# Whole-tile edge loads and one-hot builds for tiles from the third on, with the edge-load semaphores regrouped by parity

A Trainium2 kernel in raw Bass, reviewed for correctness before it was run.

## The reference

~~~python
import numpy as np
import jax
import jax.numpy as jnp
def _softmax(x, axis=-1):
    return jax.nn.softmax(x, axis=axis)
def _gelu(x):
    return jax.nn.gelu(x, approximate=True)
def _silu(x):
    return jax.nn.silu(x)
def _sigmoid(x):
    return jax.nn.sigmoid(x)
def _layernorm(x, axis=-1, eps=1e-05):
    m = jnp.mean(x, axis=axis, keepdims=True)
    v = jnp.var(x, axis=axis, keepdims=True)
    return (x - m) / jnp.sqrt(v + eps)
def _scatter_add(tgt, idx, src, axis=0):
    return tgt.at[idx].add(src)
def _segment_sum(src, seg, n):
    return jax.ops.segment_sum(src, seg, n)
kernel_name = 'mk_gnn_preln_d1_gnn_r8_f48694'
def setup_inputs(seed: int=0):
    np.random.seed(seed)
    _w = jnp.asarray
    def _rec_inputs():
        import jax
        import jax.numpy as jnp
        _gk = jax.random.key(seed)
        x = -0.0003713 + 1 * jax.random.normal(jax.random.fold_in(_gk, 1), (12500, 128), jnp.float32)
        src = jax.random.randint(jax.random.fold_in(_gk, 2), (200000,), 0, 12500, jnp.int32)
        dst = jax.random.randint(jax.random.fold_in(_gk, 3), (200000,), 0, 12500, jnp.int32)
        _o = jnp.argsort(dst, stable=True)
        src = src[_o]
        dst = dst[_o]
        edge_attr_48 = -4.21973e-05 + 0.999841 * jax.random.normal(jax.random.fold_in(_gk, 11), (200000, 48), jnp.float32)
        return (x, src, dst, edge_attr_48)
    x, src, dst, edge_attr_48 = _rec_inputs()
    def _L0_gnn_setup():
        import jax, jax.numpy as jnp
        import numpy as np
        N_NODES = 12500
        N_EDGES = 200000
        NODE_DIM = 128
        EDGE_DIM = 48
        HID = 256
        OUT_DIM = 128
        IN_DIM = NODE_DIM + EDGE_DIM
        key = jax.random.key(seed)
        ks = jax.random.split(key, 10)
        def glorot(k, fan_in, fan_out):
            s = (6.0 / (fan_in + fan_out)) ** 0.5
            return jax.random.uniform(k, (fan_in, fan_out), jnp.float32, -s, s)
        return {'x': jax.random.normal(ks[0], (N_NODES, NODE_DIM), jnp.float32), 'edge_attr': jax.random.normal(ks[1], (N_EDGES, EDGE_DIM), jnp.float32), 'edge_index': jax.random.randint(ks[2], (2, N_EDGES), 0, N_NODES, jnp.int64), 'W1': glorot(ks[3], IN_DIM, HID), 'b1': jnp.zeros((HID,), jnp.float32), 'W2': glorot(ks[4], HID, HID), 'b2': jnp.zeros((HID,), jnp.float32), 'W3': glorot(ks[5], HID, OUT_DIM), 'b3': jnp.zeros((OUT_DIM,), jnp.float32)}
    _L0_gnn_all = _L0_gnn_setup()
    _L0_gnn_in = {k: v for k, v in _L0_gnn_all.items() if k in ('W1', 'b1', 'W2', 'b2', 'W3', 'b3')}
    del _L0_gnn_all
    return {'x': x, 'src': src, 'dst': dst, 'edge_attr_48': edge_attr_48, 'L0_gnn_W1': _L0_gnn_in['W1'], 'L0_gnn_b1': _L0_gnn_in['b1'], 'L0_gnn_W2': _L0_gnn_in['W2'], 'L0_gnn_b2': _L0_gnn_in['b2'], 'L0_gnn_W3': _L0_gnn_in['W3'], 'L0_gnn_b3': _L0_gnn_in['b3']}
def reference(x, src, dst, edge_attr_48, L0_gnn_W1, L0_gnn_b1, L0_gnn_W2, L0_gnn_b2, L0_gnn_W3, L0_gnn_b3):
    import jax
    import jax.numpy as jnp
    def _L0_gnn_ref(x, edge_attr, edge_index, W1, b1, W2, b2, W3, b3):
        import jax, jax.numpy as jnp
        import numpy as np
        N_NODES = 12500
        N_EDGES = 200000
        NODE_DIM = 128
        EDGE_DIM = 48
        HID = 256
        OUT_DIM = 128
        IN_DIM = NODE_DIM + EDGE_DIM
        r_idx = edge_index[1]
        agg_edge = jax.ops.segment_sum(edge_attr, r_idx, num_segments=N_NODES)
        collected = jnp.concatenate([x, agg_edge], axis=1)
        h = jax.nn.silu(collected @ W1 + b1)
        h = jax.nn.silu(h @ W2 + b2)
        delta_u = h @ W3 + b3
        new_u = x[:, -OUT_DIM:] + delta_u
        x_ = jnp.concatenate([x[:, :-OUT_DIM], new_u], axis=-1)
        return x_
    edge_index = jnp.stack([src, dst])
    h = jnp.maximum(_layernorm(x, axis=-1), 0.0)
    x = x + _L0_gnn_ref(h, edge_attr_48, edge_index, L0_gnn_W1, L0_gnn_b1, L0_gnn_W2, L0_gnn_b2, L0_gnn_W3, L0_gnn_b3)
    return x
_drawn_inputs = setup_inputs
def setup_inputs(seed=0):
    import zlib
    import numpy as np
    out = dict(_drawn_inputs(seed))
    spreads = {'L0_gnn_b1': (0.0, 0.273), 'L0_gnn_b2': (0.0, 0.1), 'L0_gnn_b3': (0.0, 0.1)}
    factors = {}
    for name, (base, spread) in spreads.items():
        noise = np.random.default_rng([zlib.crc32(name.encode()), seed]).standard_normal(out[name].shape)
        drawn = base * np.exp(spread * noise) if base else spread * noise
        out[name] = jnp.asarray(drawn.astype(out[name].dtype))
    for name, factor in factors.items():
        out[name] = (out[name] * factor).astype(out[name].dtype)
    return out
~~~

## The kernel before

This version passed the check below.

Parts that the change does not touch are left out, as marked.

~~~python
from contextlib import ExitStack
import concourse.bass as bass
from concourse import mybir
ALU = mybir.AluOpType
ACT = mybir.ActivationFunctionType
AX = mybir.AxisListType
F32 = mybir.dt.float32
F32R = mybir.dt.float32r
I32 = mybir.dt.int32
def gnn_kernel(nc, x, dst, edge_attr, W1, b1, W2, b2, W3, b3, out):
    N, D = x.shape
    E, ED = edge_attr.shape
    HID = W1.shape[1]
    P = 128
    M = HID // P
    EPS = 1e-5
    PER = 4
    GROUP = P * PER
    NG = -(-E // GROUP)
    TAIL_P = (E - (NG - 1) * GROUP) // PER
    NPG = GROUP * N // E
    GPT = 14
    HALF = GPT // 2
    TILE = NPG * GPT
    TP = TILE // PER
    NT = -(-N // TILE)
    LAST_P = (N - (NT - 1) * TILE) // PER
    BANK = 512
    OVER = BANK - TILE
    WINDOW = 42
    REACH = (WINDOW - 1) / 2
    EARLY = 3
    SLACK = EARLY * NPG
    ROWS = 4
    FULL_ROWS = NG // P
    LAST_G = NG - FULL_ROWS * P
    FAR = float(1 << 20)
    ROW2 = 64
    MAGIC = 1.5 * 2.0 ** 23
    assert N * GROUP == NPG * E and E % PER == 0 and N % PER == 0
    SLOT = 16
    PAIRS = GPT // 2
    STAGED = PAIRS * WINDOW
    assert WINDOW <= OVER and FULL_ROWS == ROWS - 1
    LOOP_FIRST, LOOP_END = 4, 22
    WARM0, WARM1 = 10, 6
    STEPS = NT + 2
    def groups_of(i, half):
        g0 = i * GPT + half * HALF if isinstance(i, int) else 0
        n = min(HALF, NG - g0)
# ... lines 51 to 53 left out
    with ExitStack() as ctx:
        def sb(name, shape, dt=F32):
            return ctx.enter_context(nc.sbuf_tensor(name, shape, dt))
        def ps(name, shape, dt=F32):
            return ctx.enter_context(nc.psum_tensor(name, shape, dt))
        def sem(name):
            return ctx.enter_context(nc.semaphore(name))
# ... lines 61 to 94 left out
        POOL_ZEROS = 2 * TILE
        ACT_ZEROS = (POOL_ZEROS, 14 * TILE, 25 * TILE, NT * TILE + OVER)
# ... lines 97 to 134 left out
        def rows_turned(c, banks=row_banks):
            return banks[c][:, 0:PER * (P if c < FULL_ROWS else LAST_G)].rearrange("p (j r) -> p j r", j=PER)
        s_weights = sem("weights_loaded")
        s_const = sem("const_loaded")
# ... lines 139 to 146 left out
        s_off0 = sem("first_offsets_ready")
        s_small = sem("small_ready")
        s_smallT = sem("small_transposed")
        s_off = sem("offsets_ready")
        s_relrow = sem("rel_rows_ready")
        s_relT = sem("rel_transposed")
        s_rel = sem("rel_ready")
        s_gen_rows = sem("general_rows")
        s_gen_relT = sem("general_transposed")
        s_gen_raw = sem("general_edges_loaded")
        s_gen_onehot = sem("general_onehot")
        s_gen_sum = sem("general_summed")
        s_gen_chain = sem("general_chain")
        s_carry0 = sem("carry_zeroed")
        s_carry0_act = sem("carry_zeroed_by_act")
        s_edges = [sem(f"edges_loaded{k}") for k in range(4)]
        s_onehot = sem("onehot_ready")
        s_summed = sem("half_summed")
        s_stage_clear = sem("stage_clear")
        s_staged = sem("sums_staged")
        s_placed = sem("batch_placed")
        s_closed = sem("bank_closed")
        s_clear = sem("bank_clear")
        s_agg = sem("agg_ready")
        s_agg_hi = sem("agg_hi_ready")
        s_agg_lo = sem("agg_lo_ready")
        s_w_hi = sem("weights_hi_ready")
        s_w_lo = sem("weights_lo_ready")
        s_carried = sem("overhang_carried")
        s_x = [sem(f"x_loaded{k}") for k in range(2)]
        s_stats = sem("stats_ready")
# ... lines 178 to 196 left out
        block = ctx.enter_context(nc.Block())
        def wait(eng, s, count):
            if isinstance(count, int) and count <= 0:
                return
            eng.wait_ge(s, count)
# ... lines 202 to 209 left out
        def where_invalid(eng, engine_type, body):
            eng.wait_ge(s_off, 1)
            _, (flag,) = nc.values_load_multi_w_load_instructions(
                any_invalid[0:1, 0:1], engines=[engine_type], min_val=0, max_val=NG,
                skip_runtime_bounds_check_because="it counts groups")
            with eng.If(flag):
                body()
        def has(i, lag, count):
            return not isinstance(i, int) or 0 <= i - lag < count
        def slot_turn(i, parity):
            return (i - parity) // 2 + 1
        @block.sync
        def _(sp):
            rows = dst[0:FULL_ROWS * P * GROUP].rearrange("(c r e) -> r c e", r=P, e=GROUP)
            d0 = FULL_ROWS * P * GROUP
            n = TAIL_P * PER
            last_rows = dst[d0:d0 + (LAST_G - 1) * GROUP].rearrange("(r e) -> r e", e=GROUP)
            def load_edges(i, parity, half):
                n, full = groups_of(i, half)
                slot = 2 * parity + half
                wait(sp, s_summed, 2 * (i - 2) + half + 1)
                e0 = (i * GPT + half * HALF) * GROUP
                sp.dma_start(raw[:, slot, 0:full].rearrange("p g j d -> p g (j d)"),
                             edge_attr[bass.ds(e0, full * GROUP), :].rearrange(
                                 "(g p j) d -> p g (j d)", p=P, j=PER)).then_inc(s_edges[slot], 16)
                if full < n:
                    sp.dma_start(raw[0:TAIL_P, slot, full].rearrange("p j d -> p (j d)"),
                                 edge_attr[E - TAIL_P * PER:E, :].rearrange(
                                     "(p j) d -> p (j d)", j=PER)).then_inc(s_edges[slot], 16)
            def load_x(t, parity):
                wait(sp, s_plain, t - 1)
                np_ = nodes_p(t)
                of = x[bass.ds(t * TILE, np_ * PER), :].rearrange("(q p) d -> p q d", q=PER)
                for a, b in ([(0, TP)] if np_ == TP else [(0, 96), (96, np_)]):
                    sp.dma_start(x_t[a:b, parity], of[a:b]).then_inc(s_x[parity], 16)
            def store(t, parity):
                sp.wait_ge(s_out, t + 1)
                np_ = nodes_p(t)
                to = out[bass.ds(t * TILE, np_ * PER), :].rearrange("(q p) d -> p q d", q=PER)
                for a, b in ([(0, TP)] if np_ == TP else [(0, 96), (96, np_)]):
                    sp.dma_start(to[a:b], out_t[a:b, parity]).then_inc(s_stored[parity], 16)
            sp.dma_start(first_i[:, 0:FULL_ROWS], rows[:, :, 0], allow_slow_non_contiguous=True).then_inc(s_first, 16)
            sp.dma_start(dst_rows[:, 0, :], rows[:, 0, :]).then_inc(s_dst0, 16)
            sp.dma_start(first_i[0:LAST_G - 1, FULL_ROWS:ROWS], last_rows[:, 0:1],
                         allow_slow_non_contiguous=True).then_inc(s_first, 16)
            sp.dma_start(first_i[LAST_G - 1:LAST_G, FULL_ROWS:ROWS],
                         dst[E - n:E - n + 1].rearrange("(r e) -> r e", r=1)).then_inc(s_first, 16)
            load_edges(0, 0, 0)
            sp.dma_start(dst_rows[:, 1:FULL_ROWS, :], rows[:, 1:FULL_ROWS, :]).then_inc(s_dst, 16)
            sp.dma_start(dst_rows[0:LAST_G - 1, FULL_ROWS, :], last_rows).then_inc(s_dst, 16)
            sp.dma_start(dst_rows[LAST_G - 1:LAST_G, FULL_ROWS, 0:n],
                         dst[E - n:E].rearrange("(r e) -> r e", r=1)).then_inc(s_dst, 16)
            sp.dma_start(dst_rows[LAST_G - 1:LAST_G, FULL_ROWS, n:GROUP],
                         dst[E - (GROUP - n):E].rearrange("(r e) -> r e", r=1)).then_inc(s_dst, 16)
            load_edges(0, 0, 1)
            load_x(0, 0)
            load_edges(1, 1, 0)
            sp.dma_start(w2_in, W2.rearrange("(m p) n -> p m n", p=P)).then_inc(s_weights, 16)
            sp.dma_start(w1x_in, W1[0:D, :]).then_inc(s_weights, 16)
            for a in (0, ROW2):
                sp.dma_start(w1e_in[a:a + ED, :], W1[D:D + ED, :]).then_inc(s_weights, 16)
            load_edges(1, 1, 1)
            sp.dma_start(b1c[:, :], b1.rearrange("(m p) -> p m", p=P), allow_slow_non_contiguous=True).then_inc(s_const, 16)
            sp.dma_start(b2c[:, :], b2.rearrange("(m p) -> p m", p=P), allow_slow_non_contiguous=True).then_inc(s_const, 16)
            sp.dma_start(b3r[:, :], b3.rearrange("(r n) -> r n", r=1).broadcast_to([P, D])).then_inc(s_const, 16)
            sp.dma_start(w3[:, :, :], W3.rearrange("(m p) n -> p m n", p=P)).then_inc(s_const, 16)
            load_x(1, 1)
            for t in (2, 3):
                for half in range(2):
                    load_edges(t, t % 2, half)
            def general_loads():
                def load(gr, rows):
                    sp.dma_start(gen_raw[0:rows].rearrange("p j d -> p (j d)"),
                                 edge_attr[bass.ds(gr * GROUP, rows * PER), :].rearrange(
                                     "(p j) d -> p (j d)", j=PER)).then_inc(s_gen_raw, 16)
                load(0, P)
                with sp.Fori(1, NG - 1) as gr:
                    sp.wait_ge(s_gen_sum, gr * NT)
                    load(gr, P)
                sp.wait_ge(s_gen_sum, (NG - 1) * NT)
                load(NG - 1, TAIL_P)
            where_invalid(sp, mybir.EngineType.SP, general_loads)
            def step(i, parity):
                if has(i, -1, NT):
                    load_x(i + 1, 1 - parity)
                for half in range(2):
                    if has(i, -3, NT):
                        load_edges(i + 3, 1 - parity, half)
                if has(i, 2, NT):
                    store(i - 2, parity)
            pipeline(sp, step)
            sp.wait_ge(s_stored[0], 16 * (NT // 2))
            sp.wait_ge(s_stored[1], 16 * (NT // 2 + 1))
        WEIGHTS, CONSTS = 16 * 4, 16 * 4
        @block.gpsimd
        def _(pool):
            pool.iota(window_i[:, :], pattern=[[1, WINDOW]], base=0, channel_multiplier=0).then_inc(s_pool_const, 1)
            pool.iota(centre_i[:, :], pattern=[[NPG * P, ROWS]], base=0,
                      channel_multiplier=NPG).then_inc(s_pool_const, 1)
            pool.memset(zeros[:, :], 0.0).then_inc(s_pool_const, 1)
            pool.memset(ones, 1.0).then_inc(s_pool_const, 1)
            pool.wait_ge(s_pool_const, 4)
            pool.affine_select(out=ident[:, :], in_=ones, compare_op=ALU.is_equal, fill=0.0, base=0,
                               pattern=[[-1, P]], channel_multiplier=1).then_inc(s_pool_const, 1)
            pool.memset(one[:, :], 1.0).then_inc(s_pool_const, 1)
# ... lines 315 to 319 left out
            def rstd_of(i, parity):
                np_ = nodes_p(i)
                pool.wait_ge(s_eps, i + 1)
                wait(pool, s_xn, i - 1)
                wait(pool, s_nmr, i - 1)
                pool.tensor_tensor(rstd[0:np_, parity], vareps[0:np_, :], minus_half[0:np_, :],
                                   ALU.pow).then_inc(s_rstd, 1)
            def step(i, parity):
                if has(i, -1, NT):
                    rstd_of(i + 1, 1 - parity)
            pool.wait_ge(s_pool_const, 7)
# ... lines 331 to 335 left out
        def _(act):
            def clear_bank(k):
                act.activation(agg_ps[0:ED, k, :], zeros[0:ED, :].broadcast_to([ED, BANK]),
                               ACT.Copy).then_inc(s_clear, 1)
            act.wait_ge(s_pool_const, 3)
            act.activation(silu_try[:, :], zeros[:, :], ACT.Silu)
            def clear_carry(k):
                a, b = ACT_ZEROS[k:k + 2]
                act.activation(agg_carry[:, a:b], zeros[0:ED, :].broadcast_to([ED, b - a]),
                               ACT.Copy).then_inc(s_carry0_act, 1)
            def rel_of(c):
                n = P if c < FULL_ROWS else LAST_G
                act.wait_ge(s_relT, c + 1)
                act.activation(rel[:, c * P:c * P + n, :], rows_turned(c).rearrange("p j r -> p r j"),
                               ACT.Copy).then_inc(s_rel, 1)
            def stage_sums(t, parity):
                act.wait_ge(s_summed, 2 * t + 2)
                if not isinstance(t, int) or t > 1:
                    act.wait_ge(s_placed, t)
                act.activation(staged[:, parity].rearrange("d k w -> d (k w)"), stage[0:ROW2 + ED, 0:STAGED],
                               ACT.Copy).then_inc(s_staged, 1)
            act.activation(stage[:, :], zeros[:, :].broadcast_to([P, BANK]), ACT.Copy).then_inc(s_stage_clear, 1)
            for k in range(2):
                clear_bank(k)
# ... lines 360 to 372 left out
            def normalize(i, parity):
                np_ = nodes_p(i)
                act.wait_ge(s_x[parity], 16 * slot_turn(i, parity) + (16 if np_ != TP else 0))
                act.wait_ge(s_nmr, i + 1)
                wait(act, s_tp, i - 1)
                wait(act, s_plain, i - 1)
                for q in range(PER):
                    ln = act.activation(xn[0:np_, parity, q, :], x_t[0:np_, parity, q, :], ACT.Identity,
                                        bias=nmr[0:np_, parity, q:q + 1], scale=rstd[0:np_, parity, q:q + 1])
                ln.then_inc(s_xn, 1)
            def relu(t):
                n = PER * nodes_p(t)
                act.wait_ge(s_tp, t + 1)
                wait(act, s_z1, M * t)
                act.activation(hT_hi[:, 0:n], tp[:, 0:n], ACT.Relu).then_inc(s_hT, 1)
            def split_agg(t):
                n = PER * nodes_p(t)
                act.wait_ge(s_agg, t + 1)
                wait(act, s_z1, M * t)
                act.activation(agg_hilo[0:ED, 0:n], agg[:, 0:n], ACT.Copy).then_inc(s_agg_hi, 1)
            def activate2(t):
                n = PER * nodes_p(t)
                for m in range(M):
                    act.wait_ge(s_z2, M * t + m + 1)
                    wait(act, s_z3, t)
                    act.activation(h2[:, m, 0:n], z[:, m, 0:n], ACT.Silu,
                                   bias=b2c[:, m:m + 1]).then_inc(s_h2, 1)
            def activate1(t):
                n = PER * nodes_p(t)
                for m in range(M):
                    act.wait_ge(s_z1, M * t + m + 1)
                    wait(act, s_h1_lo, M * (t - 1) + m + 1)
                    act.activation(h1[:, m, 0:n], z[:, m, 0:n], ACT.Silu,
                                   bias=b1c[:, m:m + 1]).then_inc(s_h1, 1)
                    act.wait_ge(s_h1, M * t + m + 1)
                    wait(act, s_z2, M * t)
                    act.activation(h1_hi[:, m, 0:n], h1[:, m, 0:n], ACT.Copy).then_inc(s_h1_hi, 1)
            def step(i, parity):
# ... lines 411 to 431 left out
        def _(dve):
# ... lines 433 to 463 left out
            def rows_of(c):
                r = P if c < FULL_ROWS else LAST_G
                dve.tensor_scalar(rel_rows[0:r, c, :], dst_rows[0:r, c, :], g["middle"][0:r, c:c + 1], None,
                                  ALU.subtract).then_inc(s_relrow, 1)
# ... lines 468 to 491 left out
            def load_stats(i, parity):
                np_ = nodes_p(i)
                dve.wait_ge(s_x[parity], 16 * slot_turn(i, parity) + (16 if np_ != TP else 0))
                wait(dve, s_eps, i)
                wait(dve, s_nmr, i - 1)
                for q in range(PER):
                    st = dve.bn_stats(stats[0:np_, q, :], x_t[0:np_, parity, q, :])
                st.then_inc(s_stats, 1)
            def aggregate_stats(i, parity):
# ... lines 501 to 504 left out
                dve.wait_ge(s_mv, i + 1)
                wait(dve, s_rstd, i)
                dve.tensor_scalar(vareps[0:np_, :], meanvar[0:np_, parity, :, 1], EPS, None,
                                  ALU.add).then_inc(s_eps, 1)
            def shift_of_norm(i, parity):
                np_ = nodes_p(i)
                dve.wait_ge(s_rstd, i + 1)
                wait(dve, s_xn, i - 1)
                dve.scalar_tensor_tensor(nmr[0:np_, parity], meanvar[0:np_, parity, :, 0], -1.0,
                                         rstd[0:np_, parity], ALU.mult, ALU.mult).then_inc(s_nmr, 1)
            def onehot_of(i, parity, half):
                n, _ = groups_of(i, half)
                slot = 2 * parity + half
                cols = rel[:, :, :].rearrange("p g j -> p (g j)")[
                    :, bass.ds((i * GPT + half * HALF) * PER, n * PER)]
                return dve.tensor_tensor(onehot[:, slot, 0:n * PER, :],
                                         window[:, :].unsqueeze(1).broadcast_to([P, n * PER, WINDOW]),
                                         cols.unsqueeze(2).broadcast_to([P, n * PER, WINDOW]), ALU.is_equal)
            def make_onehot(i, parity, half):
                wait(dve, s_summed, 2 * (i - 2) + half + 1)
                onehot_of(i, parity, half).then_inc(s_onehot, 1)
            def weights_lo():
                dve.wait_ge(s_w_hi, 4)
                dve.wait_ge(s_pool_zero, 4)
                for lo, whole, hi in (
                        (w2_lo[:, :, :].rearrange("p m n -> p (m n)"), w2_in.rearrange("p m n -> p (m n)"),
                         w2_hi[:, :, :].rearrange("p m n -> p (m n)")),
                        (w1x_lo[:, :], w1x_in, w1x_hi[:, :]),
                        (w1e_lo[0:ED, :], w1e_in[0:ED, :], w1e_hi[0:ED, :])):
                    dve.tensor_tensor(lo, whole, hi.bitcast(F32), ALU.subtract).then_inc(s_w_lo, 1)
            dve.wait_ge(s_small0T, 1)
            place_row = z3[0:1, :, :].rearrange("p q d -> p (q d)")
            def offsets_into(b, first, last, many=1):
                g0 = b * GPT - EARLY + first
                into = offset_row[:, b * SLOT:(b + many) * SLOT].rearrange("p (b k) -> p b k", k=SLOT)[:, :, first:last]
                return dve.tensor_copy(into, place_row[:, g0:g0 + many * (last - first)].rearrange(
                    "p (b k) -> p b k", b=many))
            FULL0 = (P + EARLY) // GPT
            REST0 = (P + EARLY) % GPT
            offsets_into(0, EARLY, GPT)
            offsets_into(1, 0, GPT, FULL0 - 1)
            offsets_into(FULL0, 0, REST0).then_inc(s_off0, 1)
            dve.wait_ge(s_rel, 1)
            make_onehot(0, 0, 0)
            make_onehot(0, 0, 1)
            dve.wait_ge(s_dst, 64)
            for c in range(1, ROWS):
# ... lines 552 to 558 left out
            dve.tensor_tensor(g["placed"][:, 1:ROWS], g["chosen"][:, 1:ROWS], g["at_centre"][:, 1:ROWS],
                              ALU.add).then_inc(s_small, 1)
            make_onehot(1, 1, 0)
            load_stats(0, 0)
            dve.wait_ge(s_stats, 1)
            aggregate_stats(0, 0)
            make_onehot(1, 1, 1)
            shift_of_norm(0, 0)
            dve.wait_ge(s_smallT, 1)
            offsets_into(FULL0, REST0, GPT)
            offsets_into(FULL0 + 1, 0, GPT, NT - 2 - FULL0)
            offsets_into(NT - 1, 0, NG + EARLY - (NT - 1) * GPT)
            dve.tensor_reduce(any_invalid[:, :], invalid_sum, AX.X, ALU.max).then_inc(s_off, 1)
            weights_lo()
            dve.wait_ge(s_rel, ROWS)
            load_stats(1, 1)
            dve.wait_ge(s_stats, 2)
            aggregate_stats(1, 1)
            for half in range(2):
                make_onehot(2, 0, half)
            shift_of_norm(1, 1)
            def general_path():
                chain = [0]
                def step_of(ins):
                    chain[0] += 1
                    ins.then_inc(s_gen_chain, 1)
                    dve.wait_ge(s_gen_chain, chain[0])
                def turn(rounds, into, shift, sign):
                    for c in range(ROWS):
                        r = P if c < FULL_ROWS else LAST_G
                        dve.tensor_scalar(rel_rows[0:r, c, :], dst_rows[0:r, c, :], shift[0:r, c:c + 1], None,
                                          sign).then_inc(s_gen_rows, 1)
                    dve.wait_ge(s_gen_relT, ROWS * (rounds + 1))
                    for c in range(ROWS):
                        r = P if c < FULL_ROWS else LAST_G
                        ins = dve.tensor_copy(into[:, c * P:c * P + r, :],
                                              rows_turned(c, gen_row_banks).rearrange("p j r -> p r j"))
                    step_of(ins)
                dve.wait_ge(s_relT, ROWS)
                step_of(dve.tensor_scalar(g["ok1"][:, :], g["valid"][:, :], FAR, None, ALU.mult))
                step_of(dve.scalar_tensor_tensor(g["shift"][:, :], g["invalid"][:, :], FAR, g["middle"][:, :],
                                                 ALU.mult, ALU.add))
                dve.wait_ge(s_pool_zero, 4)
                step_of(dve.tensor_copy(tile_cols, tile_i))
                dve.wait_ge(s_carry0, 1)
                dve.wait_ge(s_carry0_act, len(ACT_ZEROS) - 1)
                turn(0, gen_rel, g["ok1"], ALU.add)
                dve.wait_ge(s_onehot, 6)
                turn(1, rel, g["shift"], ALU.subtract)
                dve.wait_ge(s_summed, 4)
                before = chain[0]
                def group(gr):
                    dve.tensor_copy(gen_cols[:, :], gen_rel[:, bass.ds(gr, 1), :].rearrange(
                        "p g j -> p (g j)")).then_inc(s_gen_chain, 1)
                    with dve.Fori(0, NT) as n:
                        dve.wait_ge(s_gen_chain, gr * (2 * NT + 1) + 2 * n + 1 + before)
                        for j in range(PER):
                            ins = dve.tensor_scalar(gen_onehot[:, j, :], tile_cols[:, :], gen_cols[:, j:j + 1], None,
                                                    ALU.is_equal)
                        ins.then_inc(s_gen_onehot, 1)
                        dve.wait_ge(s_gen_sum, gr * NT + n + 1)
                        into = agg_carry[0:ED, bass.ds(n * TILE, TILE)]
                        dve.tensor_tensor(into, z3[0:ED, :, :].rearrange("p q d -> p (q d)")[:, 0:TILE], into,
                                          ALU.add).then_inc(s_gen_chain, 1)
# ... lines 623 to 629 left out
            def carry_over(t, parity):
                n = PER * nodes_p(t)
                if isinstance(t, int) and t == NT - 1:
                    dve.wait_ge(s_placed, NT)
                else:
                    dve.wait_ge(s_closed, t + 1)
                dve.wait_ge(s_carry0, 1)
                dve.wait_ge(s_carry0_act, len(ACT_ZEROS) - 1)
                wait(dve, s_carried, t)
                wait(dve, s_agg_lo, t)
                dve.tensor_tensor(agg[:, 0:n], agg_ps[0:ED, parity, 0:n],
                                  agg_carry[:, bass.ds(t * TILE, n)], ALU.add).then_inc(s_agg, 1)
                if has(t, 0, NT - 1):
                    over = agg_carry[:, bass.ds((t + 1) * TILE, OVER)]
                    dve.tensor_tensor(over, agg_ps[0:ED, parity, TILE:BANK], over,
                                      ALU.add).then_inc(s_carried, 1)
# ... lines 646 to 650 left out
            def relu_lo(t):
                n = PER * nodes_p(t)
                dve.wait_ge(s_hT, t + 1)
                wait(dve, s_z1, M * t)
                dve.scalar_tensor_tensor(hT_lo[:, 0:n], tp[:, 0:n], 0.0, hT_hi[:, 0:n].bitcast(F32),
                                         ALU.max, ALU.subtract).then_inc(s_hT_lo, 1)
            def h1_lo_part(t, m):
                n = PER * nodes_p(t)
                dve.wait_ge(s_h1_hi, M * t + m + 1)
                wait(dve, s_z2, M * t)
                dve.tensor_tensor(h1_lo[:, m, 0:n], h1[:, m, 0:n], h1_hi[:, m, 0:n].bitcast(F32),
                                  ALU.subtract).then_inc(s_h1_lo, 1)
            def add_x(t, parity):
                np_ = nodes_p(t)
                dve.wait_ge(s_xn, t + 1)
                wait(dve, s_out, t - 1)
                dve.scalar_tensor_tensor(resid[0:np_, parity].rearrange("p q d -> p (q d)"),
                                         xn[0:np_, parity].rearrange("p q d -> p (q d)"), 0.0,
                                         x_t[0:np_, parity].rearrange("p q d -> p (q d)"),
                                         ALU.max, ALU.add).then_inc(s_plain, 1)
            def add_b3(t, parity):
                np_ = nodes_p(t)
                dve.wait_ge(s_plain, t + 1)
                if isinstance(t, int) and t == 0:
                    dve.wait_ge(s_const, CONSTS)
                dve.tensor_tensor(resid[0:np_, parity], resid[0:np_, parity],
                                  b3r[0:np_, :].unsqueeze(1).broadcast_to([np_, PER, D]),
                                  ALU.add).then_inc(s_resid, 1)
            def finish(t, parity):
                np_ = nodes_p(t)
                dve.wait_ge(s_z3, t + 1)
                dve.wait_ge(s_resid, t + 1)
                wait(dve, s_stored[parity], 16 * (slot_turn(t, parity) - 1))
                dve.tensor_tensor(out_t[0:np_, parity], z3[0:np_, :, :], resid[0:np_, parity],
                                  ALU.add).then_inc(s_out, 1)
            def step(i, parity):
                if has(i, 1, NT):
                    add_x(i - 1, 1 - parity)
                    carry_over(i - 1, 1 - parity)
                    relu_lo(i - 1)
                    agg_lo(i - 1)
                if has(i, -2, NT):
                    make_onehot(i + 2, parity, 0)
                if has(i, -1, NT):
                    load_stats(i + 1, 1 - parity)
                    dve.wait_ge(s_stats, i + 2)
                if has(i, 1, NT):
                    add_b3(i - 1, 1 - parity)
                if has(i, -1, NT):
                    aggregate_stats(i + 1, 1 - parity)
                if has(i, 1, NT):
                    h1_lo_part(i - 1, 0)
                    h1_lo_part(i - 1, 1)
                if has(i, -2, NT):
                    make_onehot(i + 2, parity, 1)
                if has(i, -1, NT):
                    shift_of_norm(i + 1, 1 - parity)
                if has(i, 2, NT):
                    finish(i - 2, parity)
            pipeline(dve, step)
        @block.tensor
        def _(pe):
            pe.wait_ge(s_pool_const, 6)
            n_groups = [P] * FULL_ROWS + [LAST_G]
            def turn_rows(c):
                r = n_groups[c]
                pe.wait_ge(s_relrow, c + 1)
                for j in range(PER):
                    tr = pe.transpose(rows_turned(c)[:, j, :],
                                      rel_rows[0:r, c, :].rearrange("r (p j) -> r j p", j=PER)[:, j, :],
# ... lines 721 to 729 left out
            def general_path():
# ... lines 731 to 748 left out
                with pe.Fori(0, NG - 1) as gr:
                    group(gr, P)
                group(NG - 1, TAIL_P)
            def batch_of(b):
                t = isinstance(b, int)
                first = 0 if t and b == 0 else -EARLY
                last = sum(groups_of(b, half)[0] for half in range(2)) if t and b == NT - 1 else GPT - EARLY
                return first, last
            def offsets_of(b):
                first, last = batch_of(b)
                _, offsets = nc.values_load_multi_w_load_instructions(
                    offset_row[0:1, bass.ds(b * SLOT + (first + EARLY), last - first)], engines=[mybir.EngineType.PE],
                    min_val=0, max_val=2 * BANK - WINDOW,
                    skip_runtime_bounds_check_because="valid groups lie within SLACK of their tile")
                return offsets
            banks = agg_ps[:, :, :].rearrange("p k n -> p (k n)")
            pe.wait_ge(s_clear, 2)
            def sum_tile(i, parity):
                counts = [groups_of(i, half) for half in range(2)]
                total = sum(n for n, _ in counts)
                wait(pe, s_staged, i)
                for pair in range(PAIRS):
                    for k in (2 * pair, 2 * pair + 1):
                        n, full = counts[k // HALF]
                        slot = 2 * parity + k // HALF
                        if k % HALF == 0:
                            pe.wait_ge(s_edges[slot], 16 * slot_turn(i, parity) + (16 if full < n else 0))
                            pe.wait_ge(s_onehot, 2 * i + k // HALF + 1)
                    for j in range(PER):
                        for side in range(2):
                            half, k = divmod(2 * pair + side, HALF)
                            if 2 * pair + side < total:
                                rows = P if k < counts[half][1] else TAIL_P
                                at = ROW2 * side
                                mm = pe.matmul(stage[at:at + ED, pair * WINDOW:(pair + 1) * WINDOW],
                                               raw[0:rows, 2 * parity + half, k, j, :],
                                               onehot[0:rows, 2 * parity + half, k * PER + j, :],
                                               start=(pair == 0 and j == 0), stop=True, skip_group_check=True,
                                               tile_position=(0, at))
                                if 2 * pair + side == HALF - 1 and j == PER - 1:
                                    mm.then_inc(s_summed, 1)
                mm.then_inc(s_summed, 1)
            def place_batch(b, parity, offsets):
                first, last = batch_of(b)
                pe.wait_ge(s_staged, b + 1)
                wait(pe, s_clear, b + 1)
                for offset, k in zip(offsets, range(first, last)):
                    group = k % GPT
                    at = ROW2 * (group % 2)
                    mm = pe.matmul(banks[0:ED, bass.ds(offset, WINDOW)], ident[0:ROW2 + ED, at:at + ED],
                                   staged[:, parity if k >= 0 else 1 - parity, group // 2, :],
                                   start=False, stop=True, skip_group_check=True)
                    if k == EARLY - 1 and has(b, 1, NT):
                        mm.then_inc(s_closed, 1)
                mm.then_inc(s_placed, 1)
            def transposes(t, parity):
                np_ = nodes_p(t)
                pe.wait_ge(s_xn, t + 1)
                wait(pe, s_hT_lo, t)
                for q in range(PER):
                    tr = pe.transpose(tp[:, q * np_:(q + 1) * np_], xn[0:np_, parity, q, :],
                                      ident[0:np_, 0:np_])
                tr.then_inc(s_tp, 1)
            def layer1(t):
                n = PER * nodes_p(t)
                pe.wait_ge(s_hT_lo, t + 1)
                if isinstance(t, int) and t == 0:
                    pe.wait_ge(s_w_lo, 3)
                    pe.wait_ge(s_w_hi, 4)
                    pe.wait_ge(s_weights, WEIGHTS)
                    pe.wait_ge(s_const, CONSTS)
                for m in range(M):
                    cols = slice(m * P, (m + 1) * P)
                    wait(pe, s_h2, M * (t - 1) + m + 1)
                    pe.matmul(z[:, m, 0:n], w1x_hi[:, cols], hT_hi[:, 0:n], start=True, stop=False)
                    pe.matmul(z[:, m, 0:n], w1x_lo[:, cols], hT_hi[:, 0:n], start=False, stop=False)
                    pe.matmul(z[:, m, 0:n], w1x_hi[:, cols], hT_lo[:, 0:n], start=False, stop=False)
                    if m == 0:
                        pe.wait_ge(s_agg_lo, t + 1)
                    pe.matmul(z[:, m, 0:n], w1e_hi[:, cols], agg_hilo[:, 0:n], start=False, stop=False)
                    pe.matmul(z[:, m, 0:n], w1e_lo[:, cols], agg_hilo[:, 0:n],
                              start=False, stop=True).then_inc(s_z1, 1)
            def layer2(t):
# ... lines 832 to 844 left out
            def layer3(t):
                np_ = nodes_p(t)
                wait(pe, s_out, t)
                pe.wait_ge(s_h2, M * t + M)
                for q in range(PER):
# ... lines 850 to 889 left out
_INS = ["x", "dst", "edge_attr_48", "L0_gnn_W1", "L0_gnn_b1", "L0_gnn_W2", "L0_gnn_b2", "L0_gnn_W3", "L0_gnn_b3"]
def kernel(**inputs):
# ... lines 892 to 897 left out
    for name in _INS:
        a = _np.ascontiguousarray(inputs[name])
        arrays[f"in_{name}_dram"] = a
        args.append(nc.dram_tensor(f"in_{name}_dram", a.shape, _mybir.dt.from_np(a.dtype), kind="ExternalInput").ap())
    out = nc.dram_tensor("out_0_dram", inputs["x"].shape, _mybir.dt.float32, kind="ExternalOutput").ap()
# ... lines 903 to 906 left out
~~~

## The change

The change replaces the two half-tile edge DMAs and two half-tile one-hot instructions of each tile by one of each, for every tile from tile 2 on. This halves the fixed cost of the edge DMAs and of the one-hot instructions in the steady loop. Tiles 0 and 1 keep their half-tile loads and builds so that the first sums can start early. The edge semaphores go from one per half slot to one per parity, and the TensorE waits are recounted to match.

~~~diff
--- before.py
+++ after.py
@@ -158,9 +158,9 @@
         s_gen_sum = sem("general_summed")
         s_gen_chain = sem("general_chain")
         s_carry0 = sem("carry_zeroed")
         s_carry0_act = sem("carry_zeroed_by_act")
-        s_edges = [sem(f"edges_loaded{k}") for k in range(4)]
+        s_edges = [sem(f"edges_loaded{k}") for k in range(2)]
         s_onehot = sem("onehot_ready")
         s_summed = sem("half_summed")
         s_stage_clear = sem("stage_clear")
         s_staged = sem("sums_staged")
@@ -224,19 +224,21 @@
             d0 = FULL_ROWS * P * GROUP
             n = TAIL_P * PER
             last_rows = dst[d0:d0 + (LAST_G - 1) * GROUP].rearrange("(r e) -> r e", e=GROUP)
             def load_edges(i, parity, half):
-                n, full = groups_of(i, half)
-                slot = 2 * parity + half
-                wait(sp, s_summed, 2 * (i - 2) + half + 1)
                 e0 = (i * GPT + half * HALF) * GROUP
-                sp.dma_start(raw[:, slot, 0:full].rearrange("p g j d -> p g (j d)"),
-                             edge_attr[bass.ds(e0, full * GROUP), :].rearrange(
-                                 "(g p j) d -> p g (j d)", p=P, j=PER)).then_inc(s_edges[slot], 16)
-                if full < n:
-                    sp.dma_start(raw[0:TAIL_P, slot, full].rearrange("p j d -> p (j d)"),
-                                 edge_attr[E - TAIL_P * PER:E, :].rearrange(
-                                     "(p j) d -> p (j d)", j=PER)).then_inc(s_edges[slot], 16)
+                sp.dma_start(raw[:, 2 * parity + half].rearrange("p g j d -> p g (j d)"),
+                             edge_attr[bass.ds(e0, HALF * GROUP), :].rearrange(
+                                 "(g p j) d -> p g (j d)", p=P, j=PER)).then_inc(s_edges[parity], 16)
+            def load_tile(i, parity):
+                full = sum(groups_of(i, half)[1] for half in range(2))
+                slots = raw[:, 2 * parity:2 * parity + 2].rearrange("p s g j d -> p (s g) (j d)")
+                wait(sp, s_summed, 2 * (i - 2) + 2)
+                sp.dma_start(slots[:, 0:full], edge_attr[bass.ds(i * GPT * GROUP, full * GROUP), :].rearrange(
+                    "(g p j) d -> p g (j d)", p=P, j=PER)).then_inc(s_edges[parity], 16)
+                if full < GPT:
+                    sp.dma_start(slots[0:TAIL_P, full], edge_attr[E - TAIL_P * PER:E, :].rearrange(
+                        "(p j) d -> p (j d)", j=PER)).then_inc(s_edges[parity], 16)
             def load_x(t, parity):
                 wait(sp, s_plain, t - 1)
                 np_ = nodes_p(t)
                 of = x[bass.ds(t * TILE, np_ * PER), :].rearrange("(q p) d -> p q d", q=PER)
@@ -274,10 +276,9 @@
             sp.dma_start(b3r[:, :], b3.rearrange("(r n) -> r n", r=1).broadcast_to([P, D])).then_inc(s_const, 16)
             sp.dma_start(w3[:, :, :], W3.rearrange("(m p) n -> p m n", p=P)).then_inc(s_const, 16)
             load_x(1, 1)
             for t in (2, 3):
-                for half in range(2):
-                    load_edges(t, t % 2, half)
+                load_tile(t, t % 2)
             def general_loads():
                 def load(gr, rows):
                     sp.dma_start(gen_raw[0:rows].rearrange("p j d -> p (j d)"),
                                  edge_attr[bass.ds(gr * GROUP, rows * PER), :].rearrange(
@@ -291,11 +292,10 @@
             where_invalid(sp, mybir.EngineType.SP, general_loads)
             def step(i, parity):
                 if has(i, -1, NT):
                     load_x(i + 1, 1 - parity)
-                for half in range(2):
-                    if has(i, -3, NT):
-                        load_edges(i + 3, 1 - parity, half)
+                if has(i, -3, NT):
+                    load_tile(i + 3, 1 - parity)
                 if has(i, 2, NT):
                     store(i - 2, parity)
             pipeline(sp, step)
             sp.wait_ge(s_stored[0], 16 * (NT // 2))
@@ -520,10 +520,18 @@
                 return dve.tensor_tensor(onehot[:, slot, 0:n * PER, :],
                                          window[:, :].unsqueeze(1).broadcast_to([P, n * PER, WINDOW]),
                                          cols.unsqueeze(2).broadcast_to([P, n * PER, WINDOW]), ALU.is_equal)
             def make_onehot(i, parity, half):
-                wait(dve, s_summed, 2 * (i - 2) + half + 1)
                 onehot_of(i, parity, half).then_inc(s_onehot, 1)
+            def make_onehots(i, parity):
+                n = sum(groups_of(i, half)[0] for half in range(2))
+                wait(dve, s_summed, 2 * (i - 2) + 2)
+                cols = rel[:, :, :].rearrange("p g j -> p (g j)")[:, bass.ds(i * GPT * PER, n * PER)]
+                slots = onehot[:, 2 * parity:2 * parity + 2].rearrange("p s e w -> p (s e) w")
+                dve.tensor_tensor(slots[:, 0:n * PER, :],
+                                  window[:, :].unsqueeze(1).broadcast_to([P, n * PER, WINDOW]),
+                                  cols.unsqueeze(2).broadcast_to([P, n * PER, WINDOW]),
+                                  ALU.is_equal).then_inc(s_onehot, 1)
             def weights_lo():
                 dve.wait_ge(s_w_hi, 4)
                 dve.wait_ge(s_pool_zero, 4)
                 for lo, whole, hi in (
@@ -573,10 +581,9 @@
             dve.wait_ge(s_rel, ROWS)
             load_stats(1, 1)
             dve.wait_ge(s_stats, 2)
             aggregate_stats(1, 1)
-            for half in range(2):
-                make_onehot(2, 0, half)
+            make_onehots(2, 0)
             shift_of_norm(1, 1)
             def general_path():
                 chain = [0]
                 def step_of(ins):
@@ -602,9 +609,9 @@
                 step_of(dve.tensor_copy(tile_cols, tile_i))
                 dve.wait_ge(s_carry0, 1)
                 dve.wait_ge(s_carry0_act, len(ACT_ZEROS) - 1)
                 turn(0, gen_rel, g["ok1"], ALU.add)
-                dve.wait_ge(s_onehot, 6)
+                dve.wait_ge(s_onehot, 5)
                 turn(1, rel, g["shift"], ALU.subtract)
                 dve.wait_ge(s_summed, 4)
                 before = chain[0]
                 def group(gr):
@@ -689,9 +696,9 @@
                     carry_over(i - 1, 1 - parity)
                     relu_lo(i - 1)
                     agg_lo(i - 1)
                 if has(i, -2, NT):
-                    make_onehot(i + 2, parity, 0)
+                    make_onehots(i + 2, parity)
                 if has(i, -1, NT):
                     load_stats(i + 1, 1 - parity)
                     dve.wait_ge(s_stats, i + 2)
                 if has(i, 1, NT):
@@ -700,10 +707,8 @@
                     aggregate_stats(i + 1, 1 - parity)
                 if has(i, 1, NT):
                     h1_lo_part(i - 1, 0)
                     h1_lo_part(i - 1, 1)
-                if has(i, -2, NT):
-                    make_onehot(i + 2, parity, 1)
                 if has(i, -1, NT):
                     shift_of_norm(i + 1, 1 - parity)
                 if has(i, 2, NT):
                     finish(i - 2, parity)
@@ -771,10 +776,14 @@
                     for k in (2 * pair, 2 * pair + 1):
                         n, full = counts[k // HALF]
                         slot = 2 * parity + k // HALF
                         if k % HALF == 0:
-                            pe.wait_ge(s_edges[slot], 16 * slot_turn(i, parity) + (16 if full < n else 0))
-                            pe.wait_ge(s_onehot, 2 * i + k // HALF + 1)
+                            if isinstance(i, int) and i < 2:
+                                pe.wait_ge(s_edges[parity], 16 * (k // HALF + 1))
+                                pe.wait_ge(s_onehot, 2 * i + k // HALF + 1)
+                            elif k == 0:
+                                pe.wait_ge(s_edges[parity], 16 * (slot_turn(i, parity) + 1) + (16 if total < GPT else 0))
+                                pe.wait_ge(s_onehot, i + 3)
                     for j in range(PER):
                         for side in range(2):
                             half, k = divmod(2 * pair + side, HALF)
                             if 2 * pair + side < total:
~~~

## The check

The check is the build for the chip, then a run in the instruction-level simulator with its race detector on. The run must end, and the outputs must be finite and agree with the reference within bounds. The ways it can end:

A. it passes
B. a data race: two accesses to the same memory (SBUF, PSUM or DRAM) that nothing orders, a PSUM bank conflict among them
C. a semaphore race: a wait that different increments can meet, or an increment or clear that is not ordered with a wait and can change what the wait sees
D. deadlock or hang: instructions wait on each other for ever, whether the build finds the cycle, the simulator stops, or the run times out
E. NaN or inf turns up in an output or on the way
F. wrong values: finite, but they differ from the reference by more than the check allows
G. a read of memory that was never written or still holds another tile's data, or an access out of bounds
H. the build refuses the kernel: no space, an operand or instruction that the hardware rules do not allow, or a check of the builder such as low-precision accumulation
I. the chip stops the program with an error

## The review, before the run

Constants: NG = 391, NT = 28, TILE = 448, GPT = 14, TAIL_P = 80. Tile 27 holds 13 groups, 12 of them full.

**Shapes and indices: safe.** For tile 27, `load_tile` computes `full` = 7 + 5 = 12. It loads groups 0–11 and then the tail into `slots[0:TAIL_P, 12]`. That is half 1, k = 5, which `sum_tile` reads with `TAIL_P` rows. `make_onehots` takes 13·4 = 52 columns from 27·56 = 1512 and ends at 1564 = 391·4. Two neighbouring slots merge into one contiguous run, as the unchanged indexing of `raw` and `onehot` implies. The larger DMA has 128·14 runs of 768 bytes, far below any descriptor limit.

**`s_onehot`: safe.** Tiles 0 and 1 give 1, 2, 3, 4, and tile 2 gives 5. Tile i ≥ 2 therefore gives i + 3, which matches `pe.wait_ge(s_onehot, i + 3)`. The general path's wait of 5 matches the preamble. VectorE increments in program order.

**Reuse of `raw` and `onehot`: safe.** Both new writers wait for `s_summed` ≥ 2(i−2)+2, when both halves of the tile two back have been multiplied. The removed waits in `load_edges` and `make_onehot` had counts ≤ 0 for i < 2.

**Deadlock: none found.**
- In VectorE step i, `make_onehots(i + 2)` needs `s_summed` ≥ 2i+2.
- The preceding `carry_over(i - 1)` already needs `s_closed` ≥ i. That comes from `place_batch(i)`, behind `s_staged` ≥ i+1, behind `s_summed` ≥ 2i+2.
- On SP and in the VectorE preamble, the second half's old wait had the same final count at the same place.

**`s_edges` totals: correct.** Tiles 0 and 1 each give 32 on their own parity, each later tile up to 26 adds 16, and tile 27 adds 32. Tile 2 waits for 16·(2+1) = 48. Tile 27 waits for 16·15 + 16 = 256. The odd parity receives 32 + 12·16 + 32 = 256. The loads of tiles 2 and 3 are issued only after the sums of tiles 0 and 1, so later increments cannot leak into earlier waits.

**`s_edges` for tiles 0 and 1: the least trusted place.** SP issues `load_edges(0, 0, 0)`, some `dst_rows` loads and then `load_edges(0, 0, 1)`, with no wait on TensorE or on the first load. Both now end in `.then_inc(s_edges[parity], 16)` with parity 0. TensorE guards half 0 with `pe.wait_ge(s_edges[parity], 16 * (k // HALF + 1))`, that is ≥ 16 out of a possible 32.

The Trainium skill's page "DMA: Bandwidth & Descriptors" says that a transfer runs on up to 16 engines which finish separately, and that one issuing queue gives no FIFO completion. It warns that two transfers in flight on one semaphore can fill each other's count. So 16 can be reached by increments of the half-1 load while part of `raw` slot 0 is unwritten.

Nothing else closes this. `s_onehot` ≥ 1 depends on dst rows and `rel`, not on edges. Tile 1 repeats the pattern on `s_edges[1]`, where `load_edges(1, 1, 0)` and `load_edges(1, 1, 1)` are separated only by weight loads.

The earlier version had one semaphore per half slot, so 16 named one load. The visible code elsewhere waits for a DMA group's full total (`s_dst` 64, `CONSTS`, `WEIGHTS`) and keeps `s_dst0` apart from `s_dst`. The wait for 32 on half 1 is sound; the wait for 16 is not. A detector that works from ordering should report it even if simulated timing delivers the right data. It would pass only if it treats completions of one queue as ordered.

**Numerics and PSUM: unchanged.** The matmuls, their order, the start flags and the `s_summed` increments are as before.

Chances: A 20%, B 6%, C 69%, D 2%, E 0.5%, F 0.5%, G 1%, H 0.5%, I 0.5%.

Forecast: C.

## The result

The version failed with a semaphore race.

~~~text
SemaphoreRace: PE (I-1646) waits for semaphore $125 edges_loaded0 >= 16, which can be met by SP (I-56) (incremented it to 16) and also by SP (I-61) (incremented it to 32): on hardware the wait may pass after either.
~~~

## The repair

A later version passed the same check. Against the failing version:

~~~diff
--- before.py
+++ after.py
@@ -153,18 +153,19 @@
         s_rel = sem("rel_ready")
         s_gen_rows = sem("general_rows")
         s_gen_relT = sem("general_transposed")
         s_gen_raw = sem("general_edges_loaded")
         s_gen_onehot = sem("general_onehot")
         s_gen_sum = sem("general_summed")
         s_gen_chain = sem("general_chain")
         s_carry0 = sem("carry_zeroed")
         s_carry0_act = sem("carry_zeroed_by_act")
+        s_edges01 = [sem(f"edges_of_0_and_1_loaded{k}") for k in range(4)]
         s_edges = [sem(f"edges_loaded{k}") for k in range(2)]
         s_onehot = sem("onehot_ready")
         s_summed = sem("half_summed")
         s_stage_clear = sem("stage_clear")
         s_staged = sem("sums_staged")
         s_placed = sem("batch_placed")
         s_closed = sem("bank_closed")
         s_clear = sem("bank_clear")
         s_agg = sem("agg_ready")
@@ -222,19 +223,19 @@
         def _(sp):
             rows = dst[0:FULL_ROWS * P * GROUP].rearrange("(c r e) -> r c e", r=P, e=GROUP)
             d0 = FULL_ROWS * P * GROUP
             n = TAIL_P * PER
             last_rows = dst[d0:d0 + (LAST_G - 1) * GROUP].rearrange("(r e) -> r e", e=GROUP)
             def load_edges(i, parity, half):
                 e0 = (i * GPT + half * HALF) * GROUP
                 sp.dma_start(raw[:, 2 * parity + half].rearrange("p g j d -> p g (j d)"),
                              edge_attr[bass.ds(e0, HALF * GROUP), :].rearrange(
-                                 "(g p j) d -> p g (j d)", p=P, j=PER)).then_inc(s_edges[parity], 16)
+                                 "(g p j) d -> p g (j d)", p=P, j=PER)).then_inc(s_edges01[2 * parity + half], 16)
             def load_tile(i, parity):
                 full = sum(groups_of(i, half)[1] for half in range(2))
                 slots = raw[:, 2 * parity:2 * parity + 2].rearrange("p s g j d -> p (s g) (j d)")
                 wait(sp, s_summed, 2 * (i - 2) + 2)
                 sp.dma_start(slots[:, 0:full], edge_attr[bass.ds(i * GPT * GROUP, full * GROUP), :].rearrange(
                     "(g p j) d -> p g (j d)", p=P, j=PER)).then_inc(s_edges[parity], 16)
                 if full < GPT:
                     sp.dma_start(slots[0:TAIL_P, full], edge_attr[E - TAIL_P * PER:E, :].rearrange(
                         "(p j) d -> p (j d)", j=PER)).then_inc(s_edges[parity], 16)
@@ -772,22 +773,22 @@
                 counts = [groups_of(i, half) for half in range(2)]
                 total = sum(n for n, _ in counts)
                 wait(pe, s_staged, i)
                 for pair in range(PAIRS):
                     for k in (2 * pair, 2 * pair + 1):
                         n, full = counts[k // HALF]
                         slot = 2 * parity + k // HALF
                         if k % HALF == 0:
                             if isinstance(i, int) and i < 2:
-                                pe.wait_ge(s_edges[parity], 16 * (k // HALF + 1))
+                                pe.wait_ge(s_edges01[slot], 16)
                                 pe.wait_ge(s_onehot, 2 * i + k // HALF + 1)
                             elif k == 0:
-                                pe.wait_ge(s_edges[parity], 16 * (slot_turn(i, parity) + 1) + (16 if total < GPT else 0))
+                                pe.wait_ge(s_edges[parity], 16 * (slot_turn(i, parity) - 1) + (16 if total < GPT else 0))
                                 pe.wait_ge(s_onehot, i + 3)
                     for j in range(PER):
                         for side in range(2):
                             half, k = divmod(2 * pair + side, HALF)
                             if 2 * pair + side < total:
                                 rows = P if k < counts[half][1] else TAIL_P
                                 at = ROW2 * side
                                 mm = pe.matmul(stage[at:at + ED, pair * WINDOW:(pair + 1) * WINDOW],
                                                raw[0:rows, 2 * parity + half, k, j, :],
~~~

## Which parts matter

Each of these was run through the same check:

- only the part of the repair at lines 162 to 162 (from `s_edges = [sem(f"edges_loaded{k}") for k in range(2)]`) of the failing version: failed with a semaphore race, as before
- the repair without its part at lines 231 to 231 (from `"(g p j) d -> p g (j d)", p=P, j=PER)).then_inc(s_edges[parity], 16)`) of the failing version: deadlocked ("DeadlockException: Deadlock detected! / simulate(): machine quiescent with 20 timeline(s) still parked — deadlock: /   core 0 I-1646: parked on SemWait { wait: SyncWait { sync_type: semaphore, id: 125, ant_name: Some("edges_of_0_and_1_loaded0"), wait_mode: sem_ge_imm, wait_value: Some(16), wait_reg: None }, receive_overhead_ns: 12 }")
- the repair without its part at lines 781 to 784 (from `pe.wait_ge(s_edges[parity], 16 * (k // HALF + 1))`) of the failing version: deadlocked ("DeadlockException: Deadlock detected! / simulate(): machine quiescent with 20 timeline(s) still parked — deadlock: /   core 0 I-1646: parked on SemWait { wait: SyncWait { sync_type: semaphore, id: 129, ant_name: Some("edges_loaded0"), wait_mode: sem_ge_imm, wait_value: Some(16), wait_reg: None }, receive_overhead_ns: 12 }")

## Why

**The fault.** The change gives both half loads of a tile one semaphore per parity. In `load_edges`, the first and second half of tile 0 both end in `.then_inc(s_edges[parity], 16)` with parity 0. SP issues `load_edges(0, 0, 0)`, then four `dst_rows` loads, then `load_edges(0, 0, 1)`. No wait on the first load or on TensorE stands between them.

TensorE guards the first half of tile 0 with `pe.wait_ge(s_edges[parity], 16 * (k // HALF + 1))`. At k = 0 that is 16, while up to 32 may arrive.

**How the message comes about.** The message names `edges_loaded0 >= 16`, SP I-56 (raising it to 16) and SP I-61 (raising it to 32). Four instruction numbers, 57 to 60, lie between the two, which fits the four `dst_rows` loads issued between the two edge loads. The numbering is read from the code and is not stated by the tool.

The two loads may be in flight together, so 16 need not mean that the first one has landed. The increments of the second can make up the count. The first-half matmuls may then read `raw` slot 0 before it is complete. `pe.wait_ge(s_onehot, ...)` does not help, because the one-hots depend on `dst` and not on the edge data.

Tile 1 has the same shape on `s_edges[1]`, with only weight loads between its two half loads. The tool reported only the first case, so tile 1 is not shown by a run.

**What the repair does.** Three parts belong together.

- `s_edges01` adds four semaphores. Declaring them alone failed with the same race.
- `load_edges` now increments `s_edges01[2 * parity + half]`. Each of these receives exactly one load of 16.
- TensorE waits with `pe.wait_ge(s_edges01[slot], 16)` for tiles 0 and 1. Only one load can meet that wait.

The later-tile wait changes from `slot_turn(i, parity) + 1` to `slot_turn(i, parity) - 1`, because tiles 0 and 1 no longer add 32 to `s_edges`. Tile 2 now waits for 16. Tile 27 waits for 13·16 + 16 = 224, which is what odd tiles 3 to 27 supply. This line is bookkeeping that follows from the split. It was not run apart from the other wait line.

**The partial repairs.** Without the changed increment, TensorE waits on `edges_of_0_and_1_loaded0` for 16 and no line increments it.

Without the changed waits, TensorE stands in `sum_tile` of tile 0, at its first half, waiting for `edges_loaded0` ≥ 16. The only remaining writer of that semaphore is `load_tile`. In SP's code, `load_tile(2, 0)` comes after all loads of tiles 0 and 1, behind `wait(sp, s_summed, 2 * (i - 2) + 2)`, that is `s_summed` ≥ 2. TensorE raises `s_summed` only later in the same `sum_tile`. So TensorE waits for SP and SP waits for TensorE. The printed message shows only the TensorE side; SP's side follows from the code.

The repair is a cure. For tiles 0 and 1 it restores what the passing first version had: a wait for 16 that one load alone can meet.

**Not involved.** `load_tile`, `make_onehots`, the `s_onehot` counts and the general path's wait of 5 are the same in the failing and the passing version.

**Not settled.** Whether the failing version would have produced right values in the simulator is not shown. Waiting for 32 before the first half of tiles 0 and 1 would also remove the ambiguity, at the cost of the early start (not run).

## On a chip

It can do harm on a chip: TensorE may multiply edge rows that have not yet landed in `raw` slot 0 and give wrong sums with no error. This rests on the Trainium skill's page "DMA: Bandwidth & Descriptors", which reports stale partitions measured on trn2 when two transfers in flight shared a semaphore. How often it would strike here, with four other loads issued between the two, is not shown.

## The review in hindsight

The review was right in both letter and place. The deciding step was to ask, for `pe.wait_ge(s_edges[parity], 16 * (k // HALF + 1))`, which increments could bring the semaphore to 16, instead of checking only that the totals agree. Its totals did agree: 48 for tile 2 and 256 for tile 27. A review that stopped there would have passed the version.

It then looked for anything that holds back the second load, found no wait between the two `load_edges` calls on SP, and ruled out `s_onehot` as a substitute guard. It also separated the sound wait for 32 from the unsound wait for 16, and cleared the later tiles because `load_tile` waits on `s_summed` first. The passing repair keeps that later-tile scheme on one semaphore per parity, which agrees with this clearance. No real flaw shows in it.

## What to carry to other kernels

When DMA semaphores are merged, check each wait for a partial count and not only the totals. If a second DMA on the same semaphore can be issued before that wait has passed, with no wait on the first DMA before it, the count does not name the first DMA, even when one queue issues both. Either give each load in flight its own semaphore, or wait for the full total of the loads that can be in flight on it and check that no further load on it can be issued before that wait, or another wait on those loads, has passed. When increments move to another semaphore, move every wait on them and recount the old one in the same edit; the two partial repairs here that left the increment or the waits behind deadlocked.
